# A change to a kernel

A Trainium2 kernel in raw Bass. Each change is traced through the code before it is run; then its result is given, and at the end why.

## The inputs

From the reference program:

~~~python
kernel_name = 'mk_gps_d2_gnn_r16_e1eab3'
~~~

The reference program's inputs, by name, type and shape:

~~~text
x: float32 [3125, 256]
src: int32 [50000]
dst: int32 [50000]
edge_weight: float32 [50000]
L0_gnn_W1: float32 [256, 256]
L0_gnn_b1: float32 [256]
L0_gnn_W2: float32 [256, 256]
L0_gnn_b2: float32 [256]
L0_mix_w_qkv: float32 [768, 256, 5]
L0_mix_bn_gamma: float32 [768]
L0_mix_bn_beta: float32 [768]
L0_mix_w_dw: float32 [768, 1, 5]
L0_mix_w_pw: float32 [768, 32, 1]
L0_mix_w_res: float32 [256, 512, 1]
L0_mix_b_res: float32 [256]
L0_ffn_Wr: float32 [256, 8]
L0_ffn_br: float32 [8]
L0_ffn_W1: float32 [8, 256, 512]
L0_ffn_b1: float32 [8, 512]
L0_ffn_W2: float32 [8, 512, 256]
L0_ffn_b2: float32 [8, 256]
L0_ffn_gamma: float32 [256]
L0_ffn_beta: float32 [256]
L1_gnn_W1: float32 [256, 1024]
L1_gnn_b1: float32 [1024]
L1_gnn_W2: float32 [1024, 256]
L1_gnn_b2: float32 [256]
L1_mix_kln_weight: float32 [8, 1, 32]
L1_mix_kln_bias: float32 [8, 1, 32]
L1_mix_vln_weight: float32 [8, 1, 32]
L1_mix_vln_bias: float32 [8, 1, 32]
L1_ffn_gate_w: float32 [256, 16]
L1_ffn_gate_b: float32 [16]
L1_ffn_w1: float32 [16, 256, 512]
L1_ffn_b1: float32 [16, 512]
L1_ffn_w2: float32 [16, 512, 256]
L1_ffn_b2: float32 [16, 256]
L1_ffn_gamma: float32 [256]
L1_ffn_beta: float32 [256]
~~~

## The kernel

This version passes the check below. Parts that the changes do not touch are left out, as marked.

~~~python
import math
from contextlib import ExitStack
import numpy as np
import concourse.bass as bass
from concourse import mybir
F32 = mybir.dt.float32
I32 = mybir.dt.int32
U32 = mybir.dt.uint32
BF16 = mybir.dt.bfloat16
ALU = mybir.AluOpType
ACT = mybir.ActivationFunctionType
AX = mybir.AxisListType
ds = bass.ds
P = 128
N = 3125
D = 256
KD = D // P
E = 50000
U = 5
T = -(-N // P)
NP = T * P
NI = T // U
TAIL = N - (T - 1) * P
assert T % U == 0
C = 4
GE = C * P
B = 4
G = -(-E // (GE * B)) * B
GB = G // B
W = 96
MAXR = -(-N // W)
NA = NP + P
BIG = 16384.0
CH = U * P
HALF = CH // 2
NCH = NP // CH
TD = 3 * D
KQ = TD // P
HID1 = 1024
F0, E0 = 512, 8
F1, E1 = 512, 16
TOPK = 2
TILES1 = (TOPK * N + E1 * (P - 1)) // P
PAIRS = -(-TILES1 // 2)
SLOTS = 2 * PAIRS * P
HC = 32
HEADS = D // HC
CAPACITY = float(math.ceil(N * 1.25 / E0))
MAXNORM = float(np.float32(1.0 - 1e-5))
ATANH_MAX = math.atanh(MAXNORM)
TINY = 1e-30
class Asked:
    def __init__(self, engine, asked, answered):
        self.engine, self.asked, self.answered, self.n = engine, asked, answered, 0
    def ask(self, instruction):
        self.n += 1
        instruction.then_inc(self.asked, 1)
        self.engine.wait_ge(self.answered, self.n)
    def take(self):
        self.n += 1
        self.engine.wait_ge(self.asked, self.n)
    def give(self, instruction):
        instruction.then_inc(self.answered, 1)
class Chain:
    def __init__(self, engine, semaphore):
        self.engine, self.semaphore = engine, semaphore
        self.before, self.n, self.base = 0, 0, None
    def __call__(self, instruction):
        instruction.then_inc(self.semaphore, 1)
        self.n += 1
        at = self.before + self.n
        self.engine.wait_ge(self.semaphore, at if self.base is None else self.base + at)
    def enter(self, i, per):
        self.before, self.n, self.per, self.base = self.before + self.n, 0, per, i * per
    def leave(self, times):
        assert self.n == self.per, (self.n, self.per)
        self.before, self.n, self.base = self.before + self.per * times, 0, None
def kernel_body(nc, A, out):
    with ExitStack() as ctx:
        def sb(name, shape, dt=F32):
            return ctx.enter_context(nc.sbuf_tensor(name, shape, dt))
        semaphores = {}
        def S(name):
            if name not in semaphores:
                semaphores[name] = ctx.enter_context(nc.semaphore(name))
            return semaphores[name]
        X = sb("X", [P, T, D])
        big = sb("big", [P, KD * NP + (KD + 1) * NA])
        XNT = big[:, 0:KD * NP].rearrange("p (k n) -> p k n", k=KD)
        ACC = big[:, KD * NP:KD * NP + (KD + 1) * NA].rearrange("p (k n) -> p k n", k=KD + 1)
        MB = sb("MB", [P, T, D])
# ... lines 92 to 97 left out
        before = sb("before", [P, P])
        pcol = sb("pcol", [P, 2])
        tables = sb("tables", [P, 4, (G + 1) * C])
        def table(k):
            return tables[:, k, :].rearrange("p (g c) -> p g c", c=C)
        idx = table(0).bitcast(I32)
# ... lines 104 to 117 left out
        rs = sb("rs", [P, T])
        nm = sb("nm", [P, T])
        sc = sb("sc", [P, 8, T])
        valid = sb("valid", [P, T])
        dinvc = sb("dinvc", [P, T])
        NWORK = 20640
        work = sb("work", [P, NWORK])
        PS = ctx.enter_context(nc.psum_tensor("PS", [P, 8, 512], F32))
        xn_dram = nc.dram_tensor("xn_table", (NP, D), F32).ap()
        xe_dram = nc.dram_tensor("expert_rows", (SLOTS + TOPK * P, D), F32).ap()
        xs_dram = nc.dram_tensor("xs_table", (NP, D), F32).ap()
        def areas(*sizes, start=0):
            at, found = start, []
            for n in sizes:
                found.append(work[:, at:at + n])
                at += n
            assert at <= NWORK, at
            return found
        def v3(ap, b):
            return ap.rearrange("p (a b) -> p a b", b=b)
# ... lines 138 to 141 left out
        GATHER = B * C * D + 3 * C * W
        xb = v3(gflat[:, 0:U * D], D)
# ... lines 144 to 196 left out
        NTILE = 2 * PAIRS
# ... lines 198 to 216 left out
        def stage_end(eng, k):
            eng.drain().then_inc(S("stages"), 1)
            eng.wait_ge(S("stages"), 5 * k)
        def col(ap, t):
            return ap[:, ds(t, 1)]
        def tile_of(ap, t):
            return ap[:, ds(t, 1), :].rearrange("p a b -> p (a b)")
        def row(ap):
            return ap.rearrange("(a n) -> a n", a=1)
        full_groups, last_group = E // GE, E % GE
        def tiles_stats(src, i):
            nc.vector.sem_inc(S("dve_seen"), 1)
            for u in range(U):
                ins = nc.vector.bn_stats(tile_of(st, i * U + u), tile_of(src, i * U + u))
            return ins
        def ln_stats(v, ch, root, eps):
            for t in range(T):
                ins = nc.vector.bn_aggr(mv[:, t, :], st[:, t, :])
            ch(ins)
            root.ask(nc.vector.tensor_scalar(rs[:, :], mv[:, :, 1], eps, None, ALU.add))
            ch(nc.vector.reciprocal(rs[:, :], rs[:, :]))
            ch(nc.vector.scalar_tensor_tensor(out=nm[:, :], in0=mv[:, :, 0], scalar=-1.0, in1=rs[:, :],
                                              op0=ALU.mult, op1=ALU.mult))
        def root_of(fn, ap, scale=1.0):
            fn.take()
            fn.give(nc.scalar.activation(ap, ap, ACT.Sqrt, scale=scale))
        def ln_tiles_dve(v, s, scaled=None, extra=None):
            with v.Fori(0, NI) as i:
                for u in range(U):
                    t = i * U + u
                    v.wait_ge(S(s + "_tp"), t + 1)
                    if s != "l1":
                        v.wait_ge(S(s + "_mb"), t + 1)
                    nc.vector.tensor_scalar(xb[:, u, :], tile_of(X, t), col(rs, t), col(nm, t),
                                            ALU.mult, ALU.add).then_inc(S(s + "_xb"), 1)
                    if scaled is not None:
                        v.wait_ge(S(s + "_xb"), t + 1)
                        nc.vector.tensor_scalar(hb[:, u, :], xb[:, u, :], col(scaled, t), None,
                                                ALU.mult).then_inc(S(s + "_hb"), 1)
                if extra is not None:
                    for u in range(U):
                        extra(i, u, i * U + u)
        def ln_tiles_pe(pe, s, scaled=False, after=None):
            if s == "f0":
                nc.tensor.matmul(PS[:, 7, 0:KD], zeros[:, :], ident[:, 0:KD], start=True, stop=False, skip_group_check=True)
            nc.tensor.sem_inc(S(s + "_tp"), U)
            with pe.Fori(0, NI) as i:
                for u in range(U):
                    t = i * U + u
                    pe.wait_ge(S(s + "_xb"), t + 1)
                    pe.wait_ge(S(s + "_free"), t + 1)
                    for k in range(KD):
                        ins = nc.tensor.transpose(PS[:, u, k * P:(k + 1) * P], xb[:, u, k * P:(k + 1) * P], ident[:, :])
                    if s == "f0":
                        for m in range(KD):
                            ins = nc.tensor.matmul(PS[:, 7, m:m + 1], xb[:, u, m * P:(m + 1) * P], ones[:, 0:1],
                                                   start=False, stop=False, skip_group_check=True)
                    if scaled:
                        pe.wait_ge(S(s + "_hb"), t + 1)
                        for k in range(KD):
                            ins = nc.tensor.transpose(PS[:, u, D + k * P:D + (k + 1) * P],
                                                      hb[:, u, k * P:(k + 1) * P], ident[:, :])
                        for m in range(KD):
                            nc.tensor.matmul(PS[:, 5 + m, 0:D], hb[:, u, m * P:(m + 1) * P], hb[:, u, :],
                                             start=False, stop=False, skip_group_check=True)
                            ins = nc.tensor.matmul(PS[:, 7, m:m + 1], hb[:, u, m * P:(m + 1) * P], ones[:, 0:1],
                                                   start=False, stop=False, skip_group_check=True)
                    ins.then_inc(S(s + "_tp"), 1)
                if after is not None:
                    for u in range(U):
                        after(i, u, i * U + u)
        def ln_tiles_pool(pool, s):
            nc.gpsimd.sem_inc(S(s + "_mb"), U)
            with pool.Fori(0, NI) as i:
                for u in range(U):
                    t = i * U + u
                    pool.wait_ge(S(s + "_xb"), t + 1)
                    pool.sem_inc(S("idxs_seen"), 1)
                    nc.gpsimd.tensor_copy(tile_of(MB, t), xb[:, u, :]).then_inc(S(s + "_mb"), 1)
        def ln_tiles_act(act, s, table=None, scaled=False):
            nc.scalar.sem_inc(S(s + "_free"), U)
            if table is not None:
                nc.scalar.sem_inc(S(s + "_mb"), U)
            with act.Fori(0, NI) as i:
                for u in range(U if table is not None else 0):
                    t = i * U + u
                    nc.scalar.activation(tile_of(MB, t), tile_of(X, t), ACT.Identity, bias=col(table[1], t),
                                         scale=col(table[0], t)).then_inc(S(s + "_mb"), 1)
                for u in range(U):
                    t = i * U + u
                    act.wait_ge(S(s + "_tp"), t + 1 + U)
                    ins = nc.scalar.activation(XNT[:, :, ds(t * P, P)], v3(PS[:, u, 0:D], P), ACT.Copy)
                    if scaled:
                        ins = nc.scalar.activation(H0T[:, :, ds(t * P, P)], v3(PS[:, u, D:2 * D], P), ACT.Copy)
                    ins.then_inc(S(s + "_free"), 1)
        def table_store(sp, s, dram):
            with sp.Fori(0, NI) as i:
                sp.wait_ge(S(s + "_mb"), i * U + 2 * U)
                sp.dma_start(dram.rearrange("(t p) d -> p t d", p=P)[:, ds(i * U, U), :],
                             MB[:, ds(i * U, U), :]).then_inc(S(s + "_table"), 16)
            sp.wait_ge(S(s + "_table"), 16 * NI)
        def gather_pool(pool, s, dram, r, b):
            for q in range(B):
                n = r * G + b * B + q
                nxt = (q + 1) % B
                pool.wait_ge(S(f"{s}_rows{nxt}"), (r * GB + b + (q + 1) // B) * (16 * C))
                nc.gpsimd.tensor_copy(idxs[:, nxt, :], tile_of(idx, b * B + q + 1)).then_inc(S(s + "_idxs"), 1)
                pool.wait_ge(S(s + "_sum"), n + 1)
                pool.wait_ge(S(s + "_idxs"), n + r + 1)
                nc.gpsimd.sem_inc(S("idxs_seen"), 1)
                for j in range(C):
                    nc.gpsimd.indirect_dma_start(
# ... lines 329 to 331 left out
        def first_indices(pool, s, r):
            if not isinstance(r, int):
                pool.wait_ge(S(s + "_idxs"), r * (G + 1))
                pool.sem_inc(S("idxs_seen"), 1)
            nc.gpsimd.tensor_copy(idxs[:, 0, :], tile_of(idx, 0)).then_inc(S(s + "_idxs"), 1)
        def gather_pe(pe, s, r, b, q, degrees):
            n = r * G + b * B + q
# ... lines 339 to 351 left out
        def windows(s, g, h, weighted):
            for j in range(C):
                at = rel[:, ds(g, 1), j:j + 1].rearrange("p a c -> p (a c)")
                wt_j = ewt[:, ds(g, 1), j:j + 1].rearrange("p a c -> p (a c)")
                if weighted:
                    nc.vector.tensor_scalar(oh16[:, h, j, :], iota[:, :], at, None, ALU.is_equal)
                    ins = nc.vector.tensor_scalar(oh[:, h, j, :], iota[:, :], at, wt_j, ALU.is_equal, ALU.mult)
                else:
                    ins = nc.vector.tensor_scalar(oh[:, h, j, :], iota[:, :], at, None, ALU.is_equal)
            ins.then_inc(S(s + "_oh"), 1)
        def gather_dve(v, s, r, b, q, weighted, step=None):
            g = b * B + q
            planes = KD + 1 if weighted else KD
            windows(s, g + 1, (q + 1) % 2, weighted)
            if step:
                step(b, q)
            v.wait_ge(S(s + "_sum"), r * G + g + 1 + B)
            start = v.value_load(base[0:1, ds(g, 1)], min_val=0, max_val=N)
            into = ACC[:, 0:planes, ds(start, W)]
            nc.vector.tensor_tensor(into, into, v3(PS[:, 5 + q % 2, 0:planes * W], W), ALU.add)\
                .then_inc(S(s + "_added"), 1)
            v.wait_ge(S(s + "_added"), r * G + g + 1 + 2)
        def next_round(v, s, r):
            nc.vector.tensor_scalar(rel[:, 0:G, :], rel[:, 0:G, :], -float(W), None, ALU.add)\
                .then_inc(S(s + "_round"), 1)
            nc.vector.tensor_scalar(base[:, :], base[:, :], float(W), float(N), ALU.add, ALU.min)\
                .then_inc(S(s + "_round"), 1)
            v.wait_ge(S(s + "_round"), r * 2 + 2)
        def gather_pool_all(pool, s, dram):
            first_indices(pool, s, 0)
            with pool.Fori(0, GB) as b:
                gather_pool(pool, s, dram, 0, b)
            more = pool.value_load(rounds[0:1, 0:1], min_val=1, max_val=MAXR)
            with pool.If(more > 1):
                with pool.Fori(1, more) as r:
                    first_indices(pool, s, r)
                    with pool.Fori(0, GB) as b:
                        gather_pool(pool, s, dram, r, b)
        def gather_pe_all(pe, s, degrees, step):
            nc.tensor.sem_inc(S(s + "_sum"), B)
            with pe.Fori(0, GB) as b:
                for q in range(B):
                    gather_pe(pe, s, 0, b, q, degrees)
                    step(b, q)
            more = pe.value_load(rounds[0:1, 0:1], min_val=1, max_val=MAXR)
            with pe.If(more > 1):
                with pe.Fori(1, more) as r:
                    with pe.Fori(0, GB) as b:
                        for q in range(B):
                            gather_pe(pe, s, r, b, q, degrees)
# ... lines 402 to 416 left out
        def slot(u):
            return PS[:, u % 4, 0:D]
        def slot_free(t, u):
            return t + 1 + {0: 4, 4: 1}.get(u, 0)
        def bank(u):
            return PS[:, u, 0:D]
        def up_pe(pe, s, c, weights, rhs, at0, units):
            for m, w in enumerate(weights):
                for h in range(2):
                    n = m * 2 + h
                    pe.wait_ge(S(s + "_upfree"), at0 + n + 1)
                    for k in range(KD):
                        ins = nc.tensor.matmul(PS[:, 4 + n % 4, 0:HALF], w[k], rhs(k, c * CH + h * HALF),
                                               start=k == 0, stop=k == KD - 1)
                    ins.then_inc(S(s + "_up"), 1)
        def up_act(act, s, c, units, at0, func, bias, into):
            for m in range(units // 2):
                for h in range(2):
                    n = m * 2 + h
                    act.wait_ge(S(s + "_up"), at0 + n + 1)
                    nc.scalar.activation(into(m)[:, h * HALF:(h + 1) * HALF], PS[:, 4 + n % 4, 0:HALF], func,
                                         bias=bias(m)).then_inc(S(s + "_upfree"), 1)
        def root_act(act, base, i):
            act.wait_ge(S("ln_var"), base + i + 1)
            nc.scalar.activation(rs5[:, :], rs5[:, :], ACT.Sqrt).then_inc(S("ln_root"), 1)
        def epilogue_act(act, base, i):
            root_act(act, base, i)
            act.wait_ge(S("ln_scale"), base + i + 1)
            act.sem_inc(S("act_seen"), 1)
            for u in range(U):
                ins = nc.scalar.activation(tile_of(MB, i * U + u), tile_of(MB, i * U + u), ACT.Identity,
                                           bias=nm5[:, u:u + 1], scale=rs5[:, u:u + 1])
            ins.then_inc(S("mbn"), 1)
# ... lines 450 to 474 left out
        EPILOGUE = 6
        @block.sync
        def _(sp):
            def load(dst, src, name):
                sp.dma_start(dst, src).then_inc(S(name), 16)
# ... lines 480 to 553 left out
            with sp.Fori(0, NI - 1) as i:
                sp.wait_ge(S("x_final"), i + 1)
                sp.dma_start(out[0:(T - U) * P, :].rearrange("(t p) d -> p t d", p=P)[:, ds(i * U, U), :],
                             X[:, ds(i * U, U), :]).then_inc(S("out"), 16)
            sp.wait_ge(S("x_final"), NI)
            sp.dma_start(out[(T - U) * P:(T - 1) * P, :].rearrange("(t p) d -> p t d", p=P),
                         X[:, T - U:T - 1, :]).then_inc(S("out"), 16)
            sp.dma_start(out[(T - 1) * P:N, :], X[0:TAIL, T - 1, :]).then_inc(S("out"), 16)
            sp.wait_ge(S("out"), 16 * (NI + 1))
        @block.gpsimd
        def _(pool):
# ... lines 565 to 594 left out
            nc.gpsimd.memset(idx[:, G, :], 0).then_inc(S("consts"), 1)
            nc.gpsimd.memset(ACC[:, :, :], 0.0).then_inc(S("consts"), 1)
            nc.gpsimd.memset(H0T[:, :, NP:NP + P], 0.0).then_inc(S("consts"), 1)
            stage_end(pool, 1)
            ln_tiles_pool(pool, "l0")
            stage_end(pool, 2)
            gather_pool_all(pool, "g0", xn_dram)
            stage_end(pool, 3)
            stage_end(pool, 4)
            ln_tiles_pool(pool, "f0")
            nc.gpsimd.memset(ACC[:, 0:KD, :], 0.0)
            pool.wait_ge(S("w_f0n"), 32)
            pool.wait_ge(S("f0_xb"), T)
            with pool.Fori(0, NI) as i:
                xx = X[:, ds(i * U, U), :]
                nc.gpsimd.tensor_tensor(xx, xx, gb0[:, 1:2, :].to_broadcast((P, U, D)), ALU.add)\
                    .then_inc(S("x_beta"), 1)
            stage_end(pool, 5)
            stage_end(pool, 6)
            gather_pool_all(pool, "g1", xs_dram)
            stage_end(pool, 7)
            stage_end(pool, 8)
            ln_tiles_pool(pool, "f1")
            stage_end(pool, 9)
            pool.wait_ge(S("f1_slots"), 1)
            pool.wait_ge(S("slots_zero"), 16 * KD)
            for t in range(T):
                if t >= U:
                    pool.wait_ge(S(f"f1_rows{t % U}"), t // U * 16 * TOPK)
                for k in range(TOPK):
                    nc.gpsimd.indirect_dma_start(
                        out=xe_dram, out_offset=bass.IndirectOffsetOnAxis(ap=slots[:, k, t:t + 1], axis=0),
                        in_=MB[:, t, :], in_offset=None).then_inc(S(f"f1_rows{t % U}"), 16)
            for u in range(U):
                pool.wait_ge(S(f"f1_rows{u}"), NI * 16 * TOPK)
            nc.gpsimd.sem_inc(S("f1_scattered"), 1)
            nc.gpsimd.sem_inc(S("f1_ys_free"), 2)
            with pool.Fori(0, PAIRS) as i:
                for k in range(2):
                    pool.wait_ge(S("f1_ys"), i * 2 + k + 1 + 2)
                    pool.sem_inc(S("idxs_seen"), 1)
                    nc.gpsimd.dma_start(xe_dram[ds((i * 2 + k) * P, P), :], ys[:, k, :]).then_inc(S(f"f1_out{k}"), 16)
                for k in range(2):
# ... lines 638 to 640 left out
            for k in range(2):
                pool.wait_ge(S(f"f1_out{k}"), PAIRS * 16)
            with pool.Fori(0, NI) as i:
                for u in range(U):
                    t = i * U + u
# ... lines 646 to 648 left out
                    pool.wait_ge(S("f1_idxs"), t + 1)
                    pool.sem_inc(S("idxs_seen"), 1)
                    for k in range(TOPK):
                        nc.gpsimd.indirect_dma_start(
# ... lines 653 to 656 left out
        def _(act):
# ... lines 658 to 664 left out
            ln_tiles_act(act, "l0", scaled=True)
# ... lines 666 to 669 left out
            def mixer_relu(t):
                act.wait_ge(S("mix_conv"), t + 1)
                act.wait_ge(S("mix_hh"), t + 1)
                for j in range(KQ):
                    nc.scalar.activation(hh[:, 2 + j, :], PS[:, j // 4, (j % 4) * P:(j % 4 + 1) * P], ACT.Relu,
                                         bias=bnt[:, j:j + 1], scale=bns[:, j:j + 1]).then_inc(S("mix_h"), 1)
                act.wait_ge(S("mix_h"), t * KQ + KQ)
                nc.scalar.activation(hsq, hh[:, 2:8, :], ACT.Square)
            mixer_relu(0)
            nc.scalar.sem_inc(S("mix_read"), 1)
            with act.Fori(0, T) as t:
# ... lines 681 to 686 left out
                act.wait_ge(S("mix_f"), t + 1)
                nc.scalar.activation(ff[:, 2, :], ff[:, 0, :], ACT.Sqrt, scale=1e-30).then_inc(S("mix_eps"), 1)
                act.wait_ge(S("mix_o"), t + 1 + 1)
                nc.scalar.activation(osq_, oo_, ACT.Square).then_inc(S("mix_osq"), 1)
                mixer_relu(t + 1)
                act.wait_ge(S("mix_ft"), t + 1 + 1)
                act.sem_inc(S("act_seen"), 1)
                nc.scalar.activation(tile_of(MB, t), PS[:, 7, D:2 * D], ACT.Copy)
                nc.scalar.activation(sc[:, 0:2, ds(t, 1)].rearrange("p k a -> p (k a)"), PS[:, 7, 0:2], ACT.Copy)\
                    .then_inc(S("mix_read"), 1)
            stage_end(act, 3)
            root_of(fn, sc[:, 0, :])
            with act.Fori(0, NI) as i:
                for u in range(U):
                    t = i * U + u
                    act.wait_ge(S("m0_ft"), t + 1)
                    nc.scalar.activation(ust_[:, 0:D], tile_of(MB, t), ACT.Square, accum_out=col(sc[:, 1, :], t))\
                        .then_inc(S("m0_sq"), 1)
                    act.wait_ge(S("m0_sq"), t + 1)
# ... lines 706 to 709 left out
            act.wait_ge(S("m0_done"), 1)
            with act.Fori(0, NI) as i:
                for u in range(U):
                    t = i * U + u
# ... lines 714 to 716 left out
                for u in range(U):
                    t = i * U + u
                    act.wait_ge(S("n0_y"), t + 1)
                    nc.scalar.activation(hb[:, u, :], tile_of(MB, t), ACT.Square,
                                         accum_out=col(sc[:, 1, :], t)).then_inc(S("n0_ss"), 1)
            root_of(fn, sc[:, 1, :])
            stage_end(act, 4)
            root_of(fn, rs[:, :])
            ln_tiles_act(act, "f0")
            for k in range(TOPK + 1):
                fn.take()
                n = E0 if k < 2 else 1
                fn.give(nc.scalar.activation(r0[0:1, 2, 0:n], r0[0:1, 1, 0:n], ACT.Exp))
            nc.scalar.sem_inc(S("f0_upfree"), 4)
            act.wait_ge(S("w_f0"), 16 * 8)
            def f0_up(c):
                act.wait_ge(S("f0_dn"), c * U + U)
                for e in range(TOPK):
                    up_act(act, "f0", c, 8, c * 16 + 8 * e, ACT.Gelu,
                           lambda m: f0b1_[:, 4 * e + m:4 * e + m + 1], lambda m: f0h[:, e, m, :])
            f0_up(0)
            with act.Fori(1, NCH) as c:
                f0_up(c)
                epilogue_act(act, 0, c - 1)
            epilogue_act(act, 0, NCH - 1)
            stage_end(act, 5)
            root_of(fn, dinvc[:, :])
            root_of(fn, rs[:, :])
            act.wait_ge(S("l1_norms"), 1)
            ln_tiles_act(act, "l1", table=(sc[:, 0, :], sc[:, 1, :]))
            stage_end(act, 6)
            for c in range(-(-T // 4)):
                act.wait_ge(S("dinv_mm"), c + 1)
                n = min(4 * P, NP - c * 4 * P)
                nc.scalar.activation(ACC[:, KD, c * 4 * P:c * 4 * P + n], PS[:, 3 + c % 2, 0:n], ACT.Copy)\
                    .then_inc(S("dinv_row"), 1)
            with act.Fori(0, T) as t:
                act.wait_ge(S("m1_c"), t + 1)
                nc.scalar.activation(csq, zb, ACT.Square).then_inc(S("m1_sq"), 1)
                act.wait_ge(S("m1_ss"), t + 1)
                nc.scalar.activation(hst[:, 2, :], hst[:, 1, :], ACT.Sqrt, scale=1.0 / (HC - 1))\
                    .then_inc(S("m1_std"), 1)
            stage_end(act, 7)
# ... lines 760 to 764 left out
            stage_end(act, 8)
            root_of(fn, rs[:, :])
            ln_tiles_act(act, "f1")
            fn.take()
            fn.give(nc.scalar.activation(sc[:, 1, :], sc[:, 0, :], ACT.Exp))
            stage_end(act, 9)
            act.wait_ge(S("f1_scattered"), 1)
            def copy_xt(n, k):
                act.wait_ge(S("f1_tx"), n + 1 + 2)
                nc.scalar.activation(xt[:, k, :, :], v3(PS[:, k, 0:D], P), ACT.Copy).then_inc(S("f1_xt"), 1)
            for k in range(2):
                copy_xt(k, k)
            with act.Fori(0, PAIRS) as i:
                for k in range(2):
                    act.wait_ge(S("f1_h"), i * 2 + k + 1)
                    act.wait_ge(S("f1_y"), i * 2 + k + 1)
                    for m in range(4):
                        ins = nc.scalar.activation(ht[:, k, m, :], PS[:, 2 + k, m * P:(m + 1) * P], ACT.Relu,
                                                   bias=b1s[:, k, m:m + 1])
                    ins.then_inc(S("f1_ht"), 1)
                for k in range(2):
                    copy_xt(i * 2 + 2 + k, k)
            stage_end(act, 10)
            with act.Fori(0, NI) as i:
                epilogue_act(act, NCH, i)
        @block.tensor
        def _(pe):
# ... lines 792 to 800 left out
            stage_end(pe, 1)
            for m in range(KD):
                nc.tensor.matmul(PS[:, 5 + m, 0:P], zeros[:, :], ident[:, :], start=True, stop=False, skip_group_check=True)
                nc.tensor.matmul(PS[:, 5 + m, P:D], zeros[:, :], ident[:, :], start=False, stop=False, skip_group_check=True)
            nc.tensor.matmul(PS[:, 7, 0:KD], zeros[:, :], ident[:, 0:KD], start=True, stop=False, skip_group_check=True)
            ln_tiles_pe(pe, "l0", scaled=True)
            for m in range(KD):
                nc.tensor.matmul(PS[:, 5 + m, 0:P], zeros[:, :], ident[:, :], start=False, stop=True, skip_group_check=True)
            nc.tensor.matmul(PS[:, 7, 0:KD], zeros[:, :], ident[:, 0:KD], start=False, stop=True,
                             skip_group_check=True).then_inc(S("gram"), 1)
            pe.wait_ge(S("w_conv"), 16 * 3)
            pe.wait_ge(S("gram_sb"), 2)
            pe.wait_ge(S("l0_free"), T + U)
            for m in range(KD):
                for h in range(2):
                    for k in range(KD):
                        ins = nc.tensor.matmul(PS[:, 2 * m + h, 0:TD // 2], gram[:, k, m * P:(m + 1) * P],
                                               wc[:, k, h * (TD // 2):(h + 1) * (TD // 2)], start=k == 0, stop=k == KD - 1)
            ins.then_inc(S("bn_cw"), 1)
            for j in range(KQ):
                for k in range(KD):
                    nc.tensor.matmul(PS[:, 7, 8 + j:9 + j], wc[:, k, j * P:(j + 1) * P], sc[:, 7, k:k + 1],
                                     start=k == 0, stop=k == KD - 1)
            pe.wait_ge(S("bn_zz"), 1)
            for j in range(KQ):
# ... lines 826 to 830 left out
            def mixer_conv(t):
                for j in range(KQ):
                    for k in range(KD):
                        ins = nc.tensor.matmul(PS[:, j // 4, (j % 4) * P:(j % 4 + 1) * P],
                                               wc[:, k, j * P:(j + 1) * P], H0T[:, k, ds(t * P, P)],
                                               start=k == 0, stop=k == KD - 1)
                ins.then_inc(S("mix_conv"), 1)
# ... lines 838 to 888 left out
            ln_tiles_pe(pe, "f0")
# ... lines 890 to 916 left out
            ln_tiles_pe(pe, "l1")
# ... lines 918 to 930 left out
            def mixer1_pe(t, q):
                if q == 3:
                    pe.wait_ge(S("m1_z"), t + 1)
                    for m in range(KD):
                        nc.tensor.matmul(PS[:, 0, m * P:(m + 1) * P], zb[:, m * P:(m + 1) * P], zb[:, m * P:(m + 1) * P],
                                         start=False, stop=False, skip_group_check=True)
                        nc.tensor.matmul(PS[:, 2, m:m + 1], zb[:, m * P:(m + 1) * P], ones[:, 0:1],
                                         start=False, stop=False, skip_group_check=True)
                    nc.tensor.matmul(PS[:, 1, 0:D], ones[:, :], zb[:, 0:D],
                                     start=False, stop=False, skip_group_check=True).then_inc(S("m1_mm"), 1)
# ... lines 941 to 965 left out
            def gate_pe(i, u, t):
                pe.wait_ge(S("f1_stg"), t + 1)
                ins = nc.tensor.matmul(PS[:, u, D:D + E1], ones[0:1, :], grow_[0:1, :], start=True, stop=False)
                for k in range(KD):
                    ins = nc.tensor.matmul(PS[:, u, D:D + E1], stg2[:, u, k, :], gate[:, k, :],
                                           start=False, stop=k == KD - 1)
                ins.then_inc(S("f1_gate"), 1)
            ln_tiles_pe(pe, "f1", after=gate_pe)
# ... lines 974 to 979 left out
            def transpose_x(n, k):
                pe.wait_ge(S(f"f1_xs{k}"), 16 + (n - k) * 8)
                for m in range(KD):
                    ins = nc.tensor.transpose(PS[:, k, m * P:(m + 1) * P], xs[:, k, m * P:(m + 1) * P], ident[:, :])
                ins.then_inc(S("f1_tx"), 1)
# ... lines 985 to 1014 left out
        def _(v):
# ... lines 1016 to 1028 left out
            v.wait_ge(S("consts"), 18)
            for q, table in enumerate((idx[:, 0:G, :], rel0[:, :, :], ewt[:, 0:G, :])):
                ch(nc.vector.tensor_copy(table.rearrange("p g c -> p c g"), v3(PS[:, q, :], P)[:, :, 0:G]))
            ch(nc.vector.tensor_copy(rel[:, 0:G, :], rel0[:, :, :]))
            ch(nc.vector.tensor_copy(base0[:, :], PS[0:1, 3, 0:G]))
# ... lines 1034 to 1036 left out
            v.wait_ge(S("x_in"), 32)
            with v.Fori(0, NI) as i:
                ch.enter(i, 1)
                ch(tiles_stats(X, i))
            ch.leave(NI)
            ln_stats(v, ch, fn, 1e-5)
            n2, n, lo, hi, ln, fac = (sc[:, k, :] for k in range(6))
            ch(nc.vector.tensor_tensor(n2, rs[:, :], rs[:, :], ALU.mult))
            ch(nc.vector.tensor_tensor(n2, n2, mv[:, :, 1], ALU.mult))
            fn.ask(nc.vector.tensor_scalar(n2, n2, float(D), TINY, ALU.mult, ALU.max))
            ch(nc.vector.tensor_scalar(lo, n, MAXNORM, None, ALU.min))
            ch(nc.vector.tensor_scalar(hi, lo, 1.0, None, ALU.add))
            ch(nc.vector.tensor_scalar(lo, lo, -1.0, 1.0, ALU.mult, ALU.add))
            ch(nc.vector.reciprocal(lo, lo))
            fn.ask(nc.vector.tensor_tensor(hi, hi, lo, ALU.mult))
            ch(nc.vector.reciprocal(lo, n))
            ch(nc.vector.scalar_tensor_tensor(out=fac, in0=ln, scalar=0.5, in1=lo, op0=ALU.mult, op1=ALU.mult))
            ch(nc.vector.tensor_scalar(lo, n2, 1.0 / 7, 1.0 / 5, ALU.mult, ALU.add))
            ch(nc.vector.tensor_tensor(lo, lo, n2, ALU.mult))
            ch(nc.vector.tensor_scalar(lo, lo, 1.0 / 3, None, ALU.add))
            ch(nc.vector.tensor_tensor(lo, lo, n2, ALU.mult))
            ch(nc.vector.scalar_tensor_tensor(out=lo, in0=lo, scalar=1.0, in1=fac, op0=ALU.add, op1=ALU.subtract))
            ch(nc.vector.scalar_tensor_tensor(out=lo, in0=n, scalar=0.05, in1=lo, op0=ALU.is_lt, op1=ALU.mult))
            ch(nc.vector.tensor_tensor(fac, fac, lo, ALU.add))
            stage_end(v, 1)
            ln_tiles_dve(v, "l0", scaled=fac)
            v.wait_ge(S("gram"), 1)
            nc.vector.tensor_scalar(sc[:, 7, 0:KD], PS[:, 7, 0:KD], 1.0 / N, None, ALU.mult).then_inc(S("gram_sb"), 1)
            v.wait_ge(S("bn_cw"), 1)
            v.wait_ge(S("w_conv"), 48)
            for m in range(KD):
                ch(nc.vector.tensor_tensor(zz[:, m, :].rearrange("p (h o) -> p h o", h=2),
                                           wc[:, m, :].rearrange("p (h o) -> p h o", h=2),
                                           PS[:, 2 * m:2 * m + 2, 0:TD // 2], ALU.mult))
            v.sem_inc(S("bn_zz"), 1)
            v.wait_ge(S("bn_sums"), 1)
            ch(nc.vector.tensor_copy(bnm, PS[:, 7, 8:8 + KQ]))
# ... lines 1074 to 1114 left out
            ch(nc.vector.scalar_tensor_tensor(out=a, in0=a, scalar=ATANH_MAX, in1=b, op0=ALU.mult, op1=ALU.min))
            with v.Fori(0, NI) as i:
                for u in range(U):
                    t = i * U + u
                    nc.vector.scalar_tensor_tensor(out=tile_of(MB, t), in0=tile_of(MB, t), scalar=col(a, t), in1=bres_,
                                                   op0=ALU.mult, op1=ALU.add).then_inc(S("m0_ft"), 1)
            v.wait_ge(S("m0_sq"), T)
            fn.ask(nc.vector.tensor_scalar(b, b, TINY, None, ALU.max))
            ch(nc.vector.reciprocal(f, c4))
            ch(nc.vector.scalar_tensor_tensor(out=f, in0=th, scalar=MAXNORM, in1=f, op0=ALU.min, op1=ALU.mult))
            with v.Fori(0, NI) as i:
                for u in range(U):
                    t = i * U + u
                    ins = nc.vector.scalar_tensor_tensor(out=tile_of(X, t), in0=tile_of(MB, t), scalar=col(f, t),
                                                         in1=tile_of(X, t), op0=ALU.mult, op1=ALU.add)
                ch.enter(i, 1)
                ch(ins)
            ch.leave(NI)
            v.sem_inc(S("m0_done"), 1)
            v.wait_ge(S("w_g0"), 64)
            nc.vector.tensor_tensor(brow_[0:1, 2 * D:3 * D], brow_[0:1, 0:D], brow_[0:1, D:2 * D], ALU.add)\
                .then_inc(S("n0_brow"), 1)
            nc.vector.sem_inc(S("n0_ps"), U)
            with v.Fori(0, NI) as i:
                for u in range(U):
                    t = i * U + u
# ... lines 1141 to 1144 left out
                for u in range(U):
                    t = i * U + u
                    v.wait_ge(S("n0_mm"), t + 1 + U)
                    nc.vector.tensor_copy(tile_of(MB, t), bank(u)).then_inc(S("n0_ps"), 1)
                    v.wait_ge(S("n0_ps"), t + 1 + U)
                    nc.vector.scalar_tensor_tensor(out=tile_of(MB, t), in0=tile_of(MB, t), scalar=0.2,
                                                   in1=tile_of(MB, t), op0=ALU.mult, op1=ALU.max).then_inc(S("n0_y"), 1)
            v.wait_ge(S("n0_ss"), T)
            fn.ask(nc.vector.tensor_scalar(b, b, 1e-24, None, ALU.max))
            ch(nc.vector.reciprocal(b, b))
            with v.Fori(0, NI) as i:
                for u in range(U):
                    t = i * U + u
                    ins = nc.vector.scalar_tensor_tensor(out=tile_of(X, t), in0=tile_of(MB, t), scalar=col(b, t),
                                                         in1=tile_of(X, t), op0=ALU.mult, op1=ALU.add)
                ch.enter(i, 2)
                ch(ins)
                ch(tiles_stats(X, i))
            ch.leave(NI)
            stage_end(v, 4)
            ln_stats(v, ch, fn, 1e-5)
            ln_tiles_dve(v, "f0")
            v.wait_ge(S("route_mm"), 1)
            nc.vector.tensor_scalar(ysum, PS[:, 7, 0:KD], 1.0 / N, None, ALU.mult).then_inc(S("f0_ysum"), 1)
            v.wait_ge(S("route_mm"), 2)
            v.wait_ge(S("w_router"), 32)
            R = lambda k, n=E0: r0[0:1, k, 0:n]
            ch(nc.vector.tensor_tensor(R(3), R(0), PS[0:1, 5, 0:E0], ALU.add))
            for k in range(2):
                ch(nc.vector.tensor_reduce(out=R(5, 1), in_=R(3), axis=AX.X, op=ALU.max))
                fn.ask(nc.vector.tensor_scalar(R(1), R(3), R(5, 1), None, ALU.subtract))
                ch(nc.vector.tensor_reduce(out=R(5, 1), in_=R(2), axis=AX.X, op=ALU.add))
                ch(nc.vector.reciprocal(R(5, 1), R(5, 1)))
                ch(nc.vector.tensor_scalar(R(4), R(2), R(5, 1), None, ALU.mult))
# ... lines 1179 to 1188 left out
            ch(nc.vector.tensor_tensor(r0[0:1, 8, 1:2], r0[0:1, 8, 0:1], R(2, 1), ALU.mult))
            v.sem_inc(S("routed"), 1)
            v.wait_ge(S("route_mm"), 3)
            ch(nc.vector.tensor_copy(wexp, PS[:, 3, 0:TOPK]))
            v.wait_ge(S("w_f0"), 16 * 8)
            for e in range(TOPK):
                ch(nc.vector.tensor_scalar(f0w2[:, e, :, :], f0w2[:, e, :, :], wexp[:, e:e + 1], None, ALU.mult))
            ch(nc.vector.tensor_scalar(f0row_[0:1, 2 * D:3 * D], f0row_[0:1, 0:D], wexp[0:1, 0:1], None, ALU.mult))
            ch(nc.vector.scalar_tensor_tensor(out=f0row_[0:1, 2 * D:3 * D], in0=f0row_[0:1, D:2 * D],
                                              scalar=wexp[0:1, 1:2], in1=f0row_[0:1, 2 * D:3 * D],
                                              op0=ALU.mult, op1=ALU.add))
            v.sem_inc(S("f0_w2s"), 1)
            v.wait_ge(S("f0_mb"), T + U)
            diag = v3(gflat[:, 0:NP], P)
            eye = ident[:, :].rearrange("p (a n) -> p a n", a=1).to_broadcast((P, T, P))
            ch(nc.vector.tensor_tensor(diag, v3(ACC[:, KD, 0:NP], P), eye, ALU.mult))
            ch(nc.vector.tensor_reduce(out=dinvc[:, :], in_=diag, axis=AX.X, op=ALU.add))
            nc.vector.sem_inc(S("f0_dfree"), U)
            v.wait_ge(S("w_f0n"), 32)
            v.wait_ge(S("x_beta"), NI)
            with v.Fori(0, NCH) as c:
                for u in range(U):
                    t = c * U + u
                    v.wait_ge(S("f0_dn"), t + 1 + U)
                    nc.vector.tensor_tensor(tile_of(MB, t), tile_of(MB, t), slot(u), ALU.add)\
                        .then_inc(S("f0_dfree"), 1)
                v.wait_ge(S("f0_dfree"), c * U + 2 * U)
                ch.enter(c, EPILOGUE)
                epilogue_dve(v, ch, 0, c, gb0, False)
            ch.leave(NCH)
            stage_end(v, 5)
            nc.vector.tensor_scalar(rel[:, 0:G, :], rel0[:, :, :], 0.0, None, ALU.add)
            nc.vector.tensor_copy(base[:, :], base0[:, :])
            dinv, some = dinvc[:, :], sc[:, 2, :]
            ch(nc.vector.tensor_scalar(some, dinv, 0.0, None, ALU.is_gt))
            fn.ask(nc.vector.tensor_scalar(dinv, dinv, 1e-12, None, ALU.max))
            ch(nc.vector.reciprocal(dinv, dinv))
            ch(nc.vector.tensor_tensor(dinv, dinv, some, ALU.mult))
            ln_stats(v, ch, fn, 1e-5)
            ch(nc.vector.tensor_tensor(sc[:, 0, :], rs[:, :], dinvc[:, :], ALU.mult))
            ch(nc.vector.tensor_tensor(sc[:, 1, :], nm[:, :], dinvc[:, :], ALU.mult))
            v.sem_inc(S("l1_norms"), 1)
            ln_tiles_dve(v, "l1")
            stage_end(v, 6)
            c1 = Chain(v, S("dve_mix1"))
            def mixer1_dve(t, q):
                z8 = v3(zb, HC)
                if q == 0:
                    c1.enter(t, 3)
                    v.wait_ge(S("m1_mm"), t + 1)
                    c1(nc.vector.tensor_scalar(zb, tile_of(X, t), col(rs, t), col(nm, t), ALU.mult, ALU.add))
                    c1(nc.vector.tensor_reduce(out=hst[:, 0, :], in_=z8, axis=AX.X, op=ALU.add))
                    c1(nc.vector.tensor_scalar(hst[:, 0, :], hst[:, 0, :], 1.0 / HC, None, ALU.mult))
                    mean = hst[:, 0, :].rearrange("p (h a) -> p h a", a=1).to_broadcast((P, HEADS, HC))
# ... lines 1243 to 1247 left out
                elif q == 2:
# ... lines 1249 to 1252 left out
                    v.wait_ge(S("m1_r"), t * 3 + 2)
                    nc.vector.tensor_scalar(hst[:, 3, :], hst[:, 3, :], col(valid, t), None, ALU.mult)\
                        .then_inc(S("m1_r"), 1)
                    v.wait_ge(S("m1_r"), t * 3 + 3)
# ... lines 1257 to 1283 left out
            with v.Fori(0, NCH) as c:
# ... lines 1285 to 1287 left out
                    nc.vector.tensor_copy(stg1[:, u, :, :], XNT[:, :, ds(t * P, P)]).then_inc(S("g1_stg"), 1)
                for u in range(U):
                    t = c * U + u
                    v.wait_ge(S("g1_dn"), t + 1 + U)
                    nc.vector.tensor_tensor(tile_of(X, t), tile_of(X, t), slot(u), ALU.add)\
                        .then_inc(S("g1_dfree"), 1)
                v.wait_ge(S("g1_dfree"), c * U + 2 * U)
                ch.enter(c, 1)
                ch(tiles_stats(X, c))
            ch.leave(NCH)
            stage_end(v, 8)
            ln_stats(v, ch, fn, 1e-5)
            def gate_dve(i, u, t):
                v.wait_ge(S("f1_free"), t + 1 + U)
                v.wait_ge(S("f1_gate"), t + 1)
                nc.vector.tensor_copy(stg2[:, u, :, :], XNT[:, :, ds(t * P, P)]).then_inc(S("f1_stg"), 1)
                v.wait_ge(S("f1_gate"), t + 1 + U)
                nc.vector.tensor_copy(tile_of(lg, t), PS[:, u, D:D + E1]).then_inc(S("f1_lg"), 1)
            ln_tiles_dve(v, "f1", extra=gate_dve)
            v.wait_ge(S("f1_lg"), T)
            for t in range(T):
                ins = nc.vector.max(out=top[:, t, :], in_=lg[:, t, :])
            ch(ins)
            for t in range(T):
                ins = nc.vector.max_index(out=topi[:, t, :], in_max=top[:, t, :], in_values=lg[:, t, :])
            ch(ins)
# ... lines 1314 to 1320 left out
            def by_node(ap):
                return ap.rearrange("p (t a) -> p t a", a=1).to_broadcast((P, T, E1))
            def by_expert(ap, n=T):
                return ap.rearrange("p (a e) -> p a e", a=1).to_broadcast((P, n, E1))
# ... lines 1325 to 1376 left out
            def expert_weights(n, k):
                e = v.value_load(eji[0:1, ds(n, 1)], min_val=0, max_val=E1 - 1)
                nc.vector.tensor_copy(b1s[:, k, :], tile_of(b1t, e))
                nc.vector.tensor_copy(w1s_[:, k * KD * F1:(k + 1) * KD * F1],
                                      e_w1[:, ds(e, 1), :, :].rearrange("p a k f -> p (a k f)")).then_inc(S("f1_w"), 1)
            def pick_bias(n, k):
                nc.vector.tensor_scalar(sel[0:96, k, :], ej_[0:96, ds(n, 1)].to_broadcast((96, P)),
                                        pcol[0:96, 1:2], None, ALU.is_equal).then_inc(S("f1_sel"), 1)
# ... lines 1385 to 1403 left out
            with v.Fori(0, NI) as i:
                for k in range(TOPK):
                    for u in range(U):
                        t = i * U + u
                        if k == 0:
                            v.wait_ge(S(f"f1_rows{u}"), (NI + i + 1) * 16 * TOPK)
                        ins = nc.vector.scalar_tensor_tensor(out=tile_of(MB, t), in0=cmb[:, u, k, :],
                                                             scalar=col((p1, p2)[k], t), in1=tile_of(MB, t),
                                                             op0=ALU.mult, op1=ALU.add)
                        ins.then_inc(S("f1_cmb" if k else "f1_cmb0"), 1)
                    if k == 0:
                        v.wait_ge(S("f1_cmb0"), i * U + U)
# ... lines 1416 to 1419 left out
def kernel(**inputs):
# ... lines 1421 to 1425 left out
    def by_partition(v):
        return np.swapaxes(v.reshape(*v.shape[:-1], -1, P), -1, -2)
# ... lines 1428 to 1444 left out
    dram = {k: nc.dram_tensor(f"in_{k}", v.shape, mybir.dt.from_np(v.dtype), kind="ExternalInput").ap()
            for k, v in laid.items()}
    out = nc.dram_tensor("out_x", (N, D), F32, kind="ExternalOutput").ap()
# ... lines 1448 to 1451 left out
~~~

## The check

Each version is built for the chip and then run in the instruction-level simulator with its race detector on. The run must end, and the outputs must be finite and agree with the reference within bounds. A version can fail by a data race, a semaphore race, a deadlock, NaN or inf, wrong values, a read of memory that it has not written, or a refusal by the build. The simulator fills memory that was never written with NaN and refuses most reads of bytes that still belong to an earlier tile.

## Change 1, to the kernel above

~~~diff
--- before.py
+++ after.py
@@ -31,6 +31,9 @@
 MAXR = -(-N // W)
 NA = NP + P
 BIG = 16384.0
+LN = ("l0", "f0", "l1", "f1")
+COPIES = ("l0", "f0", "f1")
+COPIED = 2
 CH = U * P
 HALF = CH // 2
 NCH = NP // CH
@@ -244,13 +247,13 @@
             with v.Fori(0, NI) as i:
                 for u in range(U):
                     t = i * U + u
-                    v.wait_ge(S(s + "_tp"), t + 1)
-                    if s != "l1":
-                        v.wait_ge(S(s + "_mb"), t + 1)
+                    v.wait_ge(S("ln_tp"), LN.index(s) * (T + U) + t + 1)
+                    if s != "l1" and u < COPIED:
+                        v.wait_ge(S("ln_mb"), COPIES.index(s) * (NI + 1) * COPIED + i * COPIED + u + 1)
                     nc.vector.tensor_scalar(xb[:, u, :], tile_of(X, t), col(rs, t), col(nm, t),
-                                            ALU.mult, ALU.add).then_inc(S(s + "_xb"), 1)
+                                            ALU.mult, ALU.add).then_inc(S("ln_xb"), 1)
                     if scaled is not None:
-                        v.wait_ge(S(s + "_xb"), t + 1)
+                        v.wait_ge(S("ln_xb"), LN.index(s) * T + t + 1)
                         nc.vector.tensor_scalar(hb[:, u, :], xb[:, u, :], col(scaled, t), None,
                                                 ALU.mult).then_inc(S(s + "_hb"), 1)
                 if extra is not None:
@@ -259,12 +262,12 @@
         def ln_tiles_pe(pe, s, scaled=False, after=None):
             if s == "f0":
                 nc.tensor.matmul(PS[:, 7, 0:KD], zeros[:, :], ident[:, 0:KD], start=True, stop=False, skip_group_check=True)
-            nc.tensor.sem_inc(S(s + "_tp"), U)
+            nc.tensor.sem_inc(S("ln_tp"), U)
             with pe.Fori(0, NI) as i:
                 for u in range(U):
                     t = i * U + u
-                    pe.wait_ge(S(s + "_xb"), t + 1)
-                    pe.wait_ge(S(s + "_free"), t + 1)
+                    pe.wait_ge(S("ln_xb"), LN.index(s) * T + t + 1)
+                    pe.wait_ge(S("ln_free"), LN.index(s) * (T + U) + t + 1)
                     for k in range(KD):
                         ins = nc.tensor.transpose(PS[:, u, k * P:(k + 1) * P], xb[:, u, k * P:(k + 1) * P], ident[:, :])
                     if s == "f0":
@@ -281,37 +284,40 @@
                                              start=False, stop=False, skip_group_check=True)
                             ins = nc.tensor.matmul(PS[:, 7, m:m + 1], hb[:, u, m * P:(m + 1) * P], ones[:, 0:1],
                                                    start=False, stop=False, skip_group_check=True)
-                    ins.then_inc(S(s + "_tp"), 1)
+                    ins.then_inc(S("ln_tp"), 1)
                 if after is not None:
                     for u in range(U):
                         after(i, u, i * U + u)
         def ln_tiles_pool(pool, s):
-            nc.gpsimd.sem_inc(S(s + "_mb"), U)
+            nc.gpsimd.sem_inc(S("ln_mb"), COPIED)
             with pool.Fori(0, NI) as i:
-                for u in range(U):
+                for u in range(COPIED):
+                    pool.wait_ge(S("ln_xb"), LN.index(s) * T + i * U + u + 1)
+                    pool.sem_inc(S("idxs_seen"), 1)
+                    nc.gpsimd.tensor_copy(tile_of(MB, i * U + u), xb[:, u, :]).then_inc(S("ln_mb"), 1)
+        def ln_tiles_act(act, s, scaled=False):
+            nc.scalar.sem_inc(S("ln_free"), U)
+            act.wait_ge(S("norms"), ("l0", "f0", "l1", "f1").index(s) + 1)
+            by, plus = (sc[:, 0, :], sc[:, 1, :]) if s == "l1" else (rs, nm)
+            with act.Fori(0, NI) as i:
+                for u in range(0 if s == "l1" else COPIED, U):
                     t = i * U + u
-                    pool.wait_ge(S(s + "_xb"), t + 1)
-                    pool.sem_inc(S("idxs_seen"), 1)
-                    nc.gpsimd.tensor_copy(tile_of(MB, t), xb[:, u, :]).then_inc(S(s + "_mb"), 1)
-        def ln_tiles_act(act, s, table=None, scaled=False):
-            nc.scalar.sem_inc(S(s + "_free"), U)
-            if table is not None:
-                nc.scalar.sem_inc(S(s + "_mb"), U)
-            with act.Fori(0, NI) as i:
-                for u in range(U if table is not None else 0):
+                    nc.scalar.activation(tile_of(MB, t), tile_of(X, t), ACT.Identity, bias=col(plus, t),
+                                         scale=col(by, t)).then_inc(S("ln_mb_act"), 1)
+                for u in range(U):
                     t = i * U + u
-                    nc.scalar.activation(tile_of(MB, t), tile_of(X, t), ACT.Identity, bias=col(table[1], t),
-                                         scale=col(table[0], t)).then_inc(S(s + "_mb"), 1)
-                for u in range(U):
-                    t = i * U + u
-                    act.wait_ge(S(s + "_tp"), t + 1 + U)
+                    act.wait_ge(S("ln_tp"), LN.index(s) * (T + U) + t + 1 + U)
                     ins = nc.scalar.activation(XNT[:, :, ds(t * P, P)], v3(PS[:, u, 0:D], P), ACT.Copy)
                     if scaled:
                         ins = nc.scalar.activation(H0T[:, :, ds(t * P, P)], v3(PS[:, u, D:2 * D], P), ACT.Copy)
-                    ins.then_inc(S(s + "_free"), 1)
+                    ins.then_inc(S("ln_free"), 1)
         def table_store(sp, s, dram):
             with sp.Fori(0, NI) as i:
-                sp.wait_ge(S(s + "_mb"), i * U + 2 * U)
+                if s == "l1":
+                    sp.wait_ge(S("ln_mb_act"), 2 * NI * (U - COPIED) + i * U + U)
+                else:
+                    sp.wait_ge(S("ln_mb_act"), (i + 1) * (U - COPIED))
+                    sp.wait_ge(S("ln_mb"), COPIES.index(s) * (NI + 1) * COPIED + i * COPIED + 2 * COPIED)
                 sp.dma_start(dram.rearrange("(t p) d -> p t d", p=P)[:, ds(i * U, U), :],
                              MB[:, ds(i * U, U), :]).then_inc(S(s + "_table"), 16)
             sp.wait_ge(S(s + "_table"), 16 * NI)
@@ -604,7 +610,7 @@
             ln_tiles_pool(pool, "f0")
             nc.gpsimd.memset(ACC[:, 0:KD, :], 0.0)
             pool.wait_ge(S("w_f0n"), 32)
-            pool.wait_ge(S("f0_xb"), T)
+            pool.wait_ge(S("ln_xb"), 2 * T)
             with pool.Fori(0, NI) as i:
                 xx = X[:, ds(i * U, U), :]
                 nc.gpsimd.tensor_tensor(xx, xx, gb0[:, 1:2, :].to_broadcast((P, U, D)), ALU.add)\
@@ -742,8 +748,7 @@
             stage_end(act, 5)
             root_of(fn, dinvc[:, :])
             root_of(fn, rs[:, :])
-            act.wait_ge(S("l1_norms"), 1)
-            ln_tiles_act(act, "l1", table=(sc[:, 0, :], sc[:, 1, :]))
+            ln_tiles_act(act, "l1")
             stage_end(act, 6)
             for c in range(-(-T // 4)):
                 act.wait_ge(S("dinv_mm"), c + 1)
@@ -810,7 +815,7 @@
                              skip_group_check=True).then_inc(S("gram"), 1)
             pe.wait_ge(S("w_conv"), 16 * 3)
             pe.wait_ge(S("gram_sb"), 2)
-            pe.wait_ge(S("l0_free"), T + U)
+            pe.wait_ge(S("ln_free"), T + U)
             for m in range(KD):
                 for h in range(2):
                     for k in range(KD):
@@ -1058,6 +1063,7 @@
             ch(nc.vector.scalar_tensor_tensor(out=lo, in0=lo, scalar=1.0, in1=fac, op0=ALU.add, op1=ALU.subtract))
             ch(nc.vector.scalar_tensor_tensor(out=lo, in0=n, scalar=0.05, in1=lo, op0=ALU.is_lt, op1=ALU.mult))
             ch(nc.vector.tensor_tensor(fac, fac, lo, ALU.add))
+            v.sem_inc(S("norms"), 1)
             stage_end(v, 1)
             ln_tiles_dve(v, "l0", scaled=fac)
             v.wait_ge(S("gram"), 1)
@@ -1163,6 +1169,7 @@
             ch.leave(NI)
             stage_end(v, 4)
             ln_stats(v, ch, fn, 1e-5)
+            v.sem_inc(S("norms"), 1)
             ln_tiles_dve(v, "f0")
             v.wait_ge(S("route_mm"), 1)
             nc.vector.tensor_scalar(ysum, PS[:, 7, 0:KD], 1.0 / N, None, ALU.mult).then_inc(S("f0_ysum"), 1)
@@ -1198,7 +1205,7 @@
                                               scalar=wexp[0:1, 1:2], in1=f0row_[0:1, 2 * D:3 * D],
                                               op0=ALU.mult, op1=ALU.add))
             v.sem_inc(S("f0_w2s"), 1)
-            v.wait_ge(S("f0_mb"), T + U)
+            v.wait_ge(S("ln_mb"), 2 * (NI + 1) * COPIED)
             diag = v3(gflat[:, 0:NP], P)
             eye = ident[:, :].rearrange("p (a n) -> p a n", a=1).to_broadcast((P, T, P))
             ch(nc.vector.tensor_tensor(diag, v3(ACC[:, KD, 0:NP], P), eye, ALU.mult))
@@ -1227,7 +1234,7 @@
             ln_stats(v, ch, fn, 1e-5)
             ch(nc.vector.tensor_tensor(sc[:, 0, :], rs[:, :], dinvc[:, :], ALU.mult))
             ch(nc.vector.tensor_tensor(sc[:, 1, :], nm[:, :], dinvc[:, :], ALU.mult))
-            v.sem_inc(S("l1_norms"), 1)
+            v.sem_inc(S("norms"), 1)
             ln_tiles_dve(v, "l1")
             stage_end(v, 6)
             c1 = Chain(v, S("dve_mix1"))
@@ -1297,8 +1304,9 @@
             ch.leave(NCH)
             stage_end(v, 8)
             ln_stats(v, ch, fn, 1e-5)
+            v.sem_inc(S("norms"), 1)
             def gate_dve(i, u, t):
-                v.wait_ge(S("f1_free"), t + 1 + U)
+                v.wait_ge(S("ln_free"), 3 * (T + U) + t + 1 + U)
                 v.wait_ge(S("f1_gate"), t + 1)
                 nc.vector.tensor_copy(stg2[:, u, :, :], XNT[:, :, ds(t * P, P)]).then_inc(S("f1_stg"), 1)
                 v.wait_ge(S("f1_gate"), t + 1 + U)
~~~

### Trace

1. Hunks in order.
 - Constants `LN`, `COPIES`, `COPIED = 2`.
 - `ln_tiles_dve`: waits move to shared `ln_tp`, `ln_mb`, increments to `ln_xb`; the `ln_mb` wait applies only for u < 2.
 - `ln_tiles_pe`: `ln_tp`, `ln_xb`, `ln_free` with bases per stage.
 - `ln_tiles_pool`: copies only u = 0, 1 of each group from `xb` to MB.
 - `ln_tiles_act`: waits `norms`; writes MB tiles u = 2..4 (all five in l1) from X, rs, nm (l1: sc rows 0 and 1), incrementing `ln_mb_act`.
 - `table_store`: waits on `ln_mb_act` and `ln_mb`.
 - Pool in f0: `ln_xb` at 2*T before the add of beta to X.
 - ACT l1 call: `l1_norms` wait moved inside.
 - PE: `ln_free` at T + U before the bn matmuls.
 - DVE: `norms` incremented before l0, f0, l1, f1; the `f0_mb` wait becomes `ln_mb` at 2*(NI+1)*COPIED; `gate_dve` waits on `ln_free`.

2. Counts of `ln_tp`, `ln_free` and `ln_xb`. N = 3125 gives T = 25, NI = 5, U = 5.
 - `ln_tp` gains 5 from `sem_inc` and 25 from tiles in each stage, 30 in all. The bases are 0, 30, 60, 90, which equals `LN.index(s) * (T + U)`.
 - In f0 at t = 0 DVE needs 31, met by PE's opening 5 (35). At t = 12 it needs 43, which is tile 7 transposed. At t = 24 it needs 55, which is tile 19 transposed.
 - `ln_free` has the same shape, from ACT only. `ln_xb` gains 25 a stage, bases 0, 25, 50, 75.
 - `stage_end` makes every engine drain and wait for 5*k, so a stage's counts are complete before the next begins. Each semaphore has one incrementing engine, so no wait is met by a foreign increment.

3. Counts of `ln_mb`. The pool adds 2 and then 2 per trip: 12 a stage, in l0, f0, f1 only. Bases are 0, 12, 24 by `COPIES.index(s) * (NI + 1) * COPIED`. DVE in l0 at i = 0, u = 1 needs 2, met at once; i = 1, u = 0 needs 3, the copy of tile 0; i = 4, u = 1 needs 10, the copy of tile 16, which last read `xb[:, 1, :]`. For u = 2..4 the pool no longer reads `xb`, and PE's reads are covered by `ln_tp`. The reuse of `xb` is guarded.

4. Counts of `ln_mb_act`. ACT adds 15 in l0, 15 in f0, 25 in l1. The l1 store waits 30 + i*5 + 5: first 35, last 55. The l0 store waits 3, 6, ..., 15, together with `ln_mb` at i*2 + 4: 4 first, 12 last. Both halves of each group are in MB before its DMA. A `table_store` for f0 would have a wrong base, but no hunk adds one and the printed gathers read only the l0 and l1 tables.

5. Are rs and nm written before ACT reads them? In f0, `ln_stats` ends with `ch(...)` on nm, which waits for completion, and then `v.sem_inc(S("norms"), 1)`. ACT runs `root_of(fn, rs[:, :])` first, then waits for 2. In l0 the increment follows the whole chain; in l1 it follows the two sc products; in f1 it follows `ln_stats`. The values 1, 2, 3, 4 match. ACT's wait cannot deadlock, since DVE's increment depends only on the earlier root request. Closed.

6. Operands: `activation` with `ACT.Identity`, SBUF in and out, `[P, 1]` bias and scale columns is the form l1 had; the Trainium skill's ScalarE page gives `func(scale * in + bias)`, the same value DVE puts in `xb`. Legal, and numerically equal but for rounding.

7. New reader: ACT now reads X in l0, f0 and f1. Who writes X while ACT may read it? In l0, printed writes of X come in a later stage. In f1 the printed part of stage 9 writes logits and routing, not X. In f0 the pool writes X inside the same stage: `nc.gpsimd.tensor_tensor(xx, xx, gb0[...], ALU.add)`, behind `pool.wait_ge(S("ln_xb"), 2 * T)`. That wait counts DVE's reads of X only. Does it also order ACT's reads?

8. Walk back from `ln_xb` = 50. The last DVE tile, t = 24, needed `ln_tp` 55, so PE has done tile 19. PE's tile 19 needed `ln_free` 30 + 20 = 50; the stage opened at 30 and ACT added 5, so ACT has freed 15 tiles, 0 to 14. Tile 14 closes ACT's trip i = 2. Nothing in this chain requires trip i = 3 or i = 4 of ACT, whose activations read X tiles 17, 18, 19 and 22, 23, 24.
 - DVE does not need ACT's MB tiles: its wait `ln_mb` is for u < 2, by the pool.
 - The pool's own chain does not help: its last copy waits `ln_xb` 25 + 20 + 2 = 47.
 - `nc.gpsimd.memset(ACC[:, 0:KD, :], 0.0)` takes time but waits on nothing.

9. Could another wait order them? `pool.wait_ge(S("w_f0n"), 32)` follows loads by SP in left-out lines. SP's left-out part got no hunk, so it waits on none of the renamed `f0_tp`, `f0_free`, `f0_mb`, and the diff gives it no wait on ACT's f0 reads; its exact gate is not visible. The old code waited separately for `f0_xb` at T, so the load was not itself treated as proof that X had been read. `ln_mb_act` is awaited only in `table_store`. So pool trips i = 3 (X tiles 15 to 19) and i = 4 (20 to 24) write bytes that ACT's trips 3 and 4 read, with no semaphore between them. In the old f0, ACT did not touch X at all (`table` was None), so the wait on DVE alone was sufficient.

10. If the write came first, MB would carry LN of X plus beta, which is also wrong. In typical timing ACT may finish during the ACC memset, so the values may survive; the order is still absent, and the Trainium skill's overview says engines run in parallel and synchronize only through semaphores.

11. Remaining: DVE's `ln_mb` at 24 before `diag` covers the pool's reads of `xb` in gflat, yet not ACT's writes of MB. The later `tile_of(MB, t)` addition in DVE follows `f0_dn`, whose PE work uses f0h that ACT's Gelu writes after `ln_tiles_act` on its strict FIFO queue; PE's left-out wait would carry that order. ACT's reads of rs and nm end before `ln_stats` of the next stage rewrites them, by `stage_end`. The f1 scatter of MB follows `stage_end` 9. `gate_dve` needs 90 + t + 6, the count after XNT of tile t, as before.

12. Weighing: the counts, bases and operands hold. The fault is in f0: ACT's reads of X tiles 17 to 19 and 22 to 24 against the pool's in-place addition of beta, ordered by nothing printed. The forecast is a report by the race detector on X in stage 5, before any comparison of values; the one reservation is SP's unseen gate on `w_f0n`.

Verdict before the run: it fails with a data race (chance of passing: 6 in 100).

### Result

The version failed with a data race.

~~~text
RaceCondition: Single-core race (core 0)
WRITE(X) without proper synchronization with prior op READ(X) which is Activation instruction #557, but this WRITE is only synchronized with Activation instructions through #556.
Prior Instruction I-1843 : ACT Activation out=[dt.float32@MB_set:R[Activation_tmp_1841][[6400, 128], [1, 256]]] in=[dt.float32@X_set:R[Activation_tmp_1833][[6400, 128], [1, 256]], dt.float32@nm_set:R[Activation_tmp_1837][[25, 128], [1, 1]], dt.float32@rs_set:R[Activation_tmp_1839][[25, 128], [1, 1]], 0] func=ActivationFunctionType.Identity  update:S[ln_mb_act]++1
Current Instruction I-690 :  PL TensorTensor out=[dt.float32@X_set:R[Pool_tmp_697][[6400, 128], [1, 1280]]] in=[dt.float32@X_set:R[Pool_tmp_697][[6400, 128], [1, 1280]], dt.float32@work_set+15496:[[20640, 128], [0, 5], [1, 256]]] op=AluOpType.add  update:S[x_beta]++1
~~~

## Trying a fix

Steps 7 to 9 found this fault: I-690 is the pool's beta add to X, I-1843 an Identity activation reading X, `rs` and `nm`. #556 matches step 8's tile 14 copy, #557 the read of tile 17. The pool must also await ACT's 15 + 15 = 30 increments of `ln_mb_act`.

~~~diff
--- before.py
+++ after.py
@@ -612,4 +612,5 @@
             pool.wait_ge(S("w_f0n"), 32)
             pool.wait_ge(S("ln_xb"), 2 * T)
+            pool.wait_ge(S("ln_mb_act"), 2 * NI * (U - COPIED))
             with pool.Fori(0, NI) as i:
                 xx = X[:, ds(i * U, U), :]
~~~

At 30, every f0 activation that reads X has completed, so no beta add can overtake one. ACT's f0 loop needs nothing the pool does after this wait, so no deadlock arises, and the l1 increments come only after `stage_end` 5. DVE's `x_beta` wait now also orders ACT's writes of MB before the additions. The remaining risk is a hidden second fault in left-out lines touching X, MB or a renamed semaphore. Chance of passing: 88 in 100.

The patched version passed the check.

The run confirms that the wait at 30 removes the reported race and that no second fault shows in this check; the patched version was not run on a chip. The patch cures the fault: 30 is reached only after ACT's last f0 read of X, tile 24. It gives up the overlap of the pool's first beta additions with ACT's last reads; the split of the copies stays whole. The message gives no tile, so tile 17 for #557 rests on step 8's count.

## Why change 1 failed

The rule, from the skill's overview: engines run in parallel and synchronize only through semaphores. An in-place write therefore has to be ordered, directly or through a chain of waits, after every earlier read by another engine of the bytes it overwrites. In the first kernel `table` was None in f0, so ACT did not read X there, and the pool's wait for DVE's 25 tiles was enough. The failing version could go wrong on a chip, with MB computed from X plus beta under the `rs` and `nm` of X alone; it was not run there.

The trace in hindsight. Step 5 is false where it says that DVE's increment depends only on the earlier root request: in l0 DVE's `norms` increment also needs X loaded and two more requests answered, and in l1 it needs two roots; the passing run shows that no deadlock follows. Steps 7 and 8 decided it: ACT as a new reader of X, then the walk back to tile 14. Step 10's "LN of X plus beta" is loose: the value would be `rs` times (X plus beta) plus `nm`, with both columns taken before the add. Step 9 rested partly on an inference about SP's left-out gate on `w_f0n`; the result settles that it did not order the reported read. Step 11's order for ACT's MB writes rested on a left-out PE wait. The patched version does not test it: there the added wait orders those writes too, because DVE waits for `x_beta` at NI before its addition to MB.

To carry over. When a copy moves to another engine and begins to read the source tensor instead of a staged tile, find every later write of that source and check that its waits, directly or through a chain, order it after the new reader's reads of the same bytes. A chain through buffer reuse covers only the trips it reaches, here tiles 0 to 14 of 25.
